# A change to a kernel

A Trainium2 kernel in raw Bass. Each change is traced through the code before it is run; then its result is given, and at the end why.

## The inputs

From the reference program:

~~~python
kernel_name = 'mk_adaln_d2_jaxref_r8_d8c63c'
~~~

The reference program's inputs, by name, type and shape:

~~~text
L0_attn_x: float32 [16, 256, 128]
L0_attn_Wattn: float32 [128, 384]
L0_attn_battn: float32 [384]
L0_attn_Wproj: float32 [128, 128]
L0_attn_bproj: float32 [128]
L0_attn_embk: float32 [128, 8]
L0_attn_embv: float32 [128, 8]
L0_ffn_gate_w: float32 [128, 8]
L0_ffn_c_fc: float32 [8, 128, 512]
L0_ffn_fc_bias: float32 [8, 1, 512]
L0_ffn_c_proj: float32 [8, 512, 128]
L0_ffn_proj_bias: float32 [8, 1, 128]
L0_c: float32 [16, 128]
L0_wmod: float32 [128, 768]
L1_attn_wq: float32 [128, 128]
L1_attn_bq: float32 [128]
L1_attn_wk: float32 [128, 128]
L1_attn_bk: float32 [128]
L1_attn_wv: float32 [128, 128]
L1_attn_bv: float32 [128]
L1_attn_wo: float32 [128, 128]
L1_attn_bo: float32 [128]
L1_attn_wi1: float32 [64, 128]
L1_attn_bi1: float32 [64]
L1_attn_wi2: float32 [1, 64]
L1_attn_bi2: float32 [1]
L1_ffn_Wr: float32 [128, 8]
L1_ffn_br: float32 [8]
L1_ffn_Wi: float32 [8, 128, 512]
L1_ffn_bi: float32 [8, 512]
L1_ffn_Wg: float32 [8, 128, 512]
L1_ffn_bg: float32 [8, 512]
L1_ffn_Wo: float32 [8, 512, 128]
L1_ffn_bo: float32 [8, 128]
L1_ffn_gamma: float32 [8, 128]
L1_ffn_beta: float32 [8, 128]
L1_c: float32 [16, 128]
L1_wmod: float32 [128, 768]
~~~

## The kernel

This version passes the check below. Parts that the changes do not touch are left out, as marked.

~~~python
from contextlib import ExitStack
import concourse.bass as bass
from concourse import mybir
ALU = mybir.AluOpType
ACT = mybir.ActivationFunctionType
AX = mybir.AxisListType
F32 = mybir.dt.float32
I32 = mybir.dt.int32
U32 = mybir.dt.uint32
P = 128
B, T, C, H = 16, 256, 128, 16
HD = C // H
NTOK = B * T
NT = NTOK // P
CH = 512
NCH = NTOK // CH
# ... lines 17 to 24 left out
E = 8
def view(ap, offset, dims):
    return bass.AP(ap.tensor, ap.offset + offset, [list(ap.ap[0])] + dims)
# ... lines 28 to 31 left out
def phase_semaphore(nc, k, name):
# ... lines 33 to 47 left out
def norm_phase(nc, k, name, layer, which, beside, r=None):
    shift_i, scale_i = 3 * which, 3 * which + 1
    with ExitStack() as ctx:
        def sb(n, s, dt=F32):
            return ctx.enter_context(nc.sbuf_tensor(n + name, s, dt))
        def sem(n):
            return phase_semaphore(nc, k, n + name)
        stats = sb("stats", [P, NT, 6])
        moments = sb("moments", [P, NT, 2])
        std, rstd, shift = sb("std", [P, NT]), sb("rstd", [P, NT]), sb("shift", [P, NT])
# ... lines 58 to 67 left out
        block = ctx.enter_context(nc.Block())
# ... lines 69 to 103 left out
        def _(dve):
            for n in range(NCH + 1):
                if n < NCH:
                    dve.wait_ge(turned, n + 1)
                    for j in range(4):
                        m = dve.bn_stats(stats[:, 4 * n + j, :], ps_in[:, n % 3, j * P:(j + 1) * P])
                    m.then_inc(stats_ready, 1)
                    dve.wait_ge(stats_ready, n + 1)
                    dve.nop(nofuse=True)
                    for j in range(4):
                        m = dve.bn_aggr(moments[:, 4 * n + j, :], stats[:, 4 * n + j, :])
                    m.then_inc(var_ready, 1)
                if n >= 1:
                    c = n - 1
                    dve.wait_ge(std_ready, c + 1)
                    dve.reciprocal(rstd[:, 4 * c:4 * c + 4], std[:, 4 * c:4 * c + 4]).then_inc(rstd_ready, 1)
                    dve.wait_ge(rstd_ready, c + 1)
                    if c % 2:
                        dve.scalar_tensor_tensor(out=shift[:, 4 * c:4 * c + 4], in0=moments[:, 4 * c:4 * c + 4, 0], scalar=-1.0,
                                                 in1=rstd[:, 4 * c:4 * c + 4], op0=ALU.mult, op1=ALU.mult).then_inc(shift_ready, 1)
                        continue
                    wait(dve, back, c - 2)
                    for j in range(4):
                        t = 4 * c + j
                        m = dve.tensor_scalar(normed[:, c % 3, j * P:(j + 1) * P], ps_in[:, c % 3, j * P:(j + 1) * P],
                                              moments[:, t, 0:1], rstd[:, t:t + 1], ALU.subtract, ALU.mult)
                    m.then_inc(norm_dve, 1)
        @block.scalar
        def _(act):
# ... lines 133 to 159 left out
            if r:
                act.wait_ge(logit_ready, NCH)
                act.activation(r.logits[:, :, :], ps_logit[:, 0:NT * E].rearrange("p (t e) -> p t e", e=E),
# ... lines 163 to 172 left out
def spread(sp, a, b, paced=None):
    for z in range(2):
        for t in range(TB):
# ... lines 176 to 178 left out
            sp.dma_start(a.q_spread[at:at + HD, b % 2, :, :],
                         bass.AP(a.q_dram.tensor, 64 * z * NTOK + b * T, [[NTOK, HD], [HD * NTOK, 8], [1, T]])
# ... lines 181 to 190 left out
def open_phase(nc, d, k, a):
    with ExitStack() as ctx:
        def sb(n, s, dt=F32):
            return ctx.enter_context(nc.sbuf_tensor(n, s, dt))
        def sem(n):
            return phase_semaphore(nc, k, n)
        x_rows = sb("x_rows", [P, NT, C])
# ... lines 198 to 203 left out
        stats = sb("stats0", [P, NT, 6])
        moments = sb("moments0", [P, NT, 2])
        std, rstd, shift = sb("std0", [P, NT]), sb("rstd0", [P, NT]), sb("shift0", [P, NT])
# ... lines 207 to 214 left out
        x_in = [sem(f"x_in{i}") for i in range(NCH)]
# ... lines 216 to 226 left out
        block = ctx.enter_context(nc.Block())
        @block.sync
        def _(sp):
            def rows(n):
                sp.dma_start(x_rows[:, 4 * n:4 * n + 4, :],
                             d["x"].rearrange("(n p) c -> p n c", p=P)[:, 4 * n:4 * n + 4, :]).then_inc(x_in[n], 16)
# ... lines 233 to 241 left out
            sp.dma_start(bv[:, :], bass.AP(d["L0_attn_battn"].tensor, 2 * C, [[0, P], [1, C]])).then_inc(w_in, 16)
            sp.dma_start(a.far[:, 0:1], bass.AP(d["L0_attn_embk"].tensor, (NREL - 1) * HD, [[0, H], [1, HD], [1, 1]]),
# ... lines 244 to 249 left out
            for line, emb in ((a.ek_line, d["L0_attn_embk"]), (a.ev_line, d["L0_attn_embv"])):
                sp.dma_start(line[0:NREL, :], bass.AP(emb.tensor, 0, [[0, NREL], [1, HD]])).then_inc(line_out, 16)
                sp.dma_start(line[NREL:2 * NREL, :], emb[:, :]).then_inc(line_out, 16)
                sp.dma_start(line[2 * NREL:REL_W, :],
                             bass.AP(emb.tensor, (NREL - 1) * HD, [[0, REL_W - 2 * NREL], [1, HD]])).then_inc(line_out, 16)
            sp.wait_ge(line_out, 16 * 6)
            for line, skew in ((a.ek_line, a.ek_skew), (a.ev_line, a.ev_skew)):
                sp.dma_start(bass.AP(skew.tensor, 0, [[SKEW_W + HD, P], [1, SKEW_W]]),
                             bass.AP(line.tensor, 0, [[0, P], [1, SKEW_W]])).then_inc(skew_out, 16)
# ... lines 259 to 263 left out
            sp.dma_start(ek_wide[:, :], bass.AP(a.ek_skew.tensor, NREL * HD,
                                                [[SKEW_W, P], [1, (T + 2 * TB) * HD]])).then_inc(table_in, 16)
            sp.dma_start(a.ev[:, :], bass.AP(a.ev_skew.tensor, NREL * HD, [[SKEW_W, P], [1, T * HD]])).then_inc(table_in, 16)
# ... lines 267 to 317 left out
        def _(pe):
            def rows_in(n):
                pe.wait_ge(x_in[n], 16)
# ... lines 321 to 343 left out
            rows_in(0)
# ... lines 345 to 348 left out
            rows_in(1)
# ... lines 350 to 357 left out
            for i in range(NCH + 2):
                if 2 <= i < NCH:
                    rows_in(i)
# ... lines 361 to 410 left out
        def _(dve):
            step = Chain(dve, dve_step)
            def chunk_stats(n):
                dve.wait_ge(x_in[n], 16)
# ... lines 415 to 481 left out
def rel_attention_phase(nc, k, a):
    with ExitStack() as ctx:
        def sb(n, s, dt=F32):
            return ctx.enter_context(nc.sbuf_tensor(n, s, dt))
        def sem(n):
            return phase_semaphore(nc, k, n)
# ... lines 488 to 502 left out
        y_done, inv_copied, y_ready, projd, gated, added = (sem(n) for n in ("y_done", "inv_copied", "y_ready", "projd", "gated", "added"))
        summed, inv_ready, inv_spread, inv_turned = (sem(n) for n in ("summed", "inv_ready", "inv_spread", "inv_turned"))
        block = ctx.enter_context(nc.Block())
        PAIRS = NP * B
        STEPS = PAIRS + NP + 1
        def exists(m):
            return 0 <= m < PAIRS
# ... lines 510 to 515 left out
        def store(m, ch):
            return 0 if m % NP < 2 else 1 + ch
# ... lines 518 to 526 left out
        def _(sp):
            for b in range(2, B):
                if b % 2 == 0:
                    sp.wait_ge(a.q_out[b // 2], 16)
                sp.wait_ge(a.rel_ready, b - 1)
                spread(sp, a, b, score)
        @block.gpsimd
        def _(pool):
# ... lines 535 to 540 left out
            def add(b):
                pool.wait_ge(gated, b + 1)
# ... lines 543 to 565 left out
        def _(pe):
# ... lines 567 to 600 left out
            def rel_values(m):
# ... lines 602 to 604 left out
                for w in range(4):
                    for ch in range(len(chunks(m))):
                        for g in range(4):
                            u = 2 * (w % 2) + g // 2
                            t0 = PAIR * j + 16 * w + 4 * g - P * ch
                            x = pe.matmul(ps_r[rows(g), 64 * w:64 * (w + 1)], a.ev[:, HD * t0:HD * (t0 + 4)],
                                          view(probT[:, store(m, ch), 0, (2 * j + w // 2) % 4, :], u * QUADRANT + 4 * (g % 2),
# ... lines 612 to 614 left out
            def values(b, half):
                pe.wait_ge(copied, turns(NP * b + 2 * half + 2))
                pe.wait_ge(v_ready, b + 1)
                if half == 0:
                    wait(pe, gated, b)
# ... lines 620 to 641 left out
            def project(b):
                pe.wait_ge(y_ready, b + 1)
                pe.matmul(ps_y[:, 0, :], a.wproj[:, :], y_T[:, b % 2, :], start=True, stop=True).then_inc(projd, 1)
            for m in range(STEPS):
                b, j = place(m)
                tail = 1 <= b <= B
                if exists(m):
                    scores(m)
                if j == 0:
                    if b >= 2:
                        fold(b - 2, (3,))
                    if exists(m - 1):
# ... lines 654 to 657 left out
                elif j == 1:
                    if tail:
                        values(b - 1, 0)
                    if exists(m - 1):
                        turn(m - 1, 0)
                        turn(m - 1, 1)
                elif j == 2:
                    if exists(m - 1):
# ... lines 666 to 669 left out
                else:
                    if exists(m - 1):
# ... lines 672 to 674 left out
                    if exists(m - 1):
# ... lines 676 to 678 left out
                if exists(m - 1):
                    rel_values(m - 1)
        @block.vector
        def _(dve):
# ... lines 683 to 706 left out
            def normalize(b):
# ... lines 708 to 711 left out
                dve.tensor_tensor(y_T[:, b % 2, :], ps_y[:, 0, :], inv_y[:, :], ALU.mult).then_inc(y_ready, 1)
            dve.memset(probT[:, 0, :, :, :], 0.0)
            dve.memset(probT[:, 2, :, :, :], 0.0).then_inc(low_clear, 1)
            for m in range(STEPS):
                b, j = place(m)
                if exists(m - 2):
                    mask(m - 2)
                if exists(m):
# ... lines 720 to 722 left out
                if exists(m - 1):
# ... lines 724 to 727 left out
        def _(act):
            def exp(m):
                act.wait_ge(subbed, m + 1)
                p_ = split(prob[:, m % 2, 0, :], m)
                act.activation(p_, p_, ACT.Exp).then_inc(expd, 1)
            def copy(m, s):
                j = m % NP
                t = turns(m) + s * len(chunks(m))
                for ch, ks in chunks(m):
                    act.wait_ge(turned, t + 1)
                    act.activation(probT[0:ks, store(m, ch), :, (2 * j + s) % 4, :],
                                   ps_t[0:ks, t % 2, :].rearrange("p (g c) -> p g c", g=GROUPS), ACT.Copy).then_inc(copied, 1)
                    t += 1
            def gate(b):
                act.wait_ge(projd, b + 1)
                wait(act, added, b - 1)
                act.activation(upd[:, b % 2, :], ps_y[:, 0, :], ACT.Identity, scale=k.mod[:, 0, 2, b:b + 1],
                               bias=a.gate_bias[:, b:b + 1]).then_inc(gated, 1)
            act.wait_ge(low_clear, 1)
            for m in range(STEPS):
                b, j = place(m)
                if exists(m - 1):
                    copy(m - 1, 0)
                    copy(m - 1, 1)
                if exists(m):
                    exp(m)
                if j == 0 and b >= 2:
                    gate(b - 2)
KEPT = max(1, int(T * 0.3))
def sparse_loads(sp, d, a):
# ... lines 758 to 766 left out
    sp.dma_start(a.bi2[:, :], bass.AP(d["L1_attn_bi2"].tensor, 0, [[0, P], [1, 1]]),
                 allow_slow_non_contiguous=True).then_inc(a.w_in, 16)
    for i, name in enumerate(("bk", "bv")):
        sp.dma_start(a.bkv[:, i * C:(i + 1) * C],
                     bass.AP(d["L1_attn_" + name].tensor, 0, [[0, P], [1, C]])).then_inc(a.w_in, 16)
    sp.wait_ge(a.w_in, 16 * 12)
TINY = 2.0 ** -126
def middle_phase(nc, k, r, a):
    with ExitStack() as ctx:
        def sb(n, s, dt=F32):
            return ctx.enter_context(nc.sbuf_tensor(n, s, dt))
        def sem(n):
            return phase_semaphore(nc, k, n)
# ... lines 780 to 782 left out
        before = sb("before", [P, 2, T])
        got, rows_in = r.got, r.rows_in
        part = sb("part", [P, 3, 4, C])
        both = sb("both", [P, 2, 4, C])
        stats = sb("stats1", [P, NT, 6])
        moments = sb("moments1", [P, NT, 2])
        std, rstd, shift = sb("std1", [P, NT]), sb("rstd1", [P, NT]), sb("shift1", [P, NT])
# ... lines 790 to 793 left out
        imp_col = sb("imp_col", [P, NT])
# ... lines 795 to 803 left out
        turned, stats_ready, var_ready, std_ready = sem("turned_m"), sem("stats_ready_m"), sem("var_ready_m"), sem("std_ready_m")
        rstd_ready, shift_ready, norm_done = sem("rstd_ready_m"), sem("shift_ready_m"), sem("norm_done_m")
        back, h_ready, const_ready = sem("back_m"), sem("h_ready_m"), sem("const_ready_m")
        w_turned, w_copied, wi2_ready, pool_step = sem("w_turned1"), sem("w_copied1"), sem("wi2_ready"), sem("pool_step_m")
        q_ready, kv_ready, hid_ready, imp_ready = sem("q_ready1"), sem("kv_ready1"), sem("hid_ready1"), sem("imp_ready1")
        q_copied, kv_copied, hid_copied, imp_copied = sem("q_copied1"), sem("kv_copied1"), sem("hid_copied1"), sem("imp_copied1")
        col_turned, col_ready, ranked, bq_ready = sem("col_turned"), sem("col_ready"), sem("ranked"), sem("bq_ready")
        block = ctx.enter_context(nc.Block())
# ... lines 812 to 824 stand in the diff
            step(pool.memset(a.head_mask[:, :], 1.0))
            for p in range(4):
                m = a.head_mask[4 * HD * p:4 * HD * (p + 1), :]
                step(pool.affine_select(out=m, in_=m, compare_op=ALU.is_ge, fill=0.0, base=0,
                                        pattern=[[-HD, 4]], channel_multiplier=1))
                step(pool.affine_select(out=m, in_=m, compare_op=ALU.is_ge, fill=0.0, base=HD - 1,
# ... lines 831 to 836 stand in the diff
                pe.wait_ge(both_ready, 4 * (n + 1))
                wait(pe, added, n)
                for j in range(4):
                    m = pe.transpose(ps_c[:, j * P:(j + 1) * P], both[:, n % 2, j, :], k.ident[:, :])
                m.then_inc(combined, 1)
            def to_rows(n):
                pe.wait_ge(added, n + 1)
                wait(pe, norm_done, n - 1)
# ... lines 845 to 892 left out
                    columns(i - 4)
                if chunk(i - 3):
                    keys_values(i - 3, 0)
                    importance(i - 3)
                if chunk(i):
                    combine(i)
                if chunk(i - 3):
                    keys_values(i - 3, 1)
# ... lines 901 to 907 stand in the diff
                    act.activation(part[:, n % 3, j, :], got[:, 0, t, :], ACT.Copy, scale=r.weight[:, t:t + 1]).then_inc(part_ready, 1)
            def deviation(n):
                act.wait_ge(var_ready, n + 1)
                act.activation(std[:, 4 * n:4 * n + 4], moments[:, 4 * n:4 * n + 4, 1], ACT.Sqrt,
                               bias=k.eps[:, 0:1]).then_inc(std_ready, 1)
            def normalize(n):
                act.wait_ge(shift_ready, n + 1)
                wait(act, back, n - 1)
# ... lines 916 to 960 left out
        def _(dve):
# ... lines 962 to 979 left out
            def weigh(n):
                wait(dve, combined, n - 1)
                for j in range(4):
                    t = 4 * n + j
                    dve.wait_ge(part_ready, t + 1)
                    dve.scalar_tensor_tensor(out=both[:, n % 2, j, :], in0=got[:, 1, t, :], scalar=r.weight[:, NT + t:NT + t + 1],
# ... lines 986 to 998 left out
            def rank(n):
                dve.wait_ge(col_turned, n + 1)
                if n == 0:
                    dve.wait_ge(const_ready, 1)
# ... lines 1003 to 1032 left out
def sparse_attention_phase(nc, k, a):
    with ExitStack() as ctx:
        def sb(n, s, dt=F32):
            return ctx.enter_context(nc.sbuf_tensor(n, s, dt))
        def sem(n):
            return phase_semaphore(nc, k, n)
# ... lines 1039 to 1051 left out
        selected, gathered, k_ready, v_ready = sem("selected"), sem("gathered"), sem("k_ready4"), sem("v_ready4")
        score, maxed, subbed, expd, summed = (sem(n) for n in ("score1", "maxed1", "subbed1", "expd1", "summed1"))
        turned, copied, inv_ready, inv_spread = (sem(n) for n in ("turned1", "copied1", "inv_ready1", "inv_spread1"))
        y_done, inv_copied, y_ready, projd = (sem(n) for n in ("y_done1", "inv_copied1", "y_ready1", "projd1"))
        gated, added, cleared = sem("gated1"), sem("added1"), sem("cleared1")
        block = ctx.enter_context(nc.Block())
        k_at, v_at = 0, P
        ROUNDS = 2 * B
        def exists(m):
            return 0 <= m < ROUNDS
# ... lines 1062 to 1064 left out
        def _(pe):
            def gather(b):
# ... lines 1067 to 1075 left out
                m.then_inc(gathered, 1)
# ... lines 1077 to 1092 left out
            def values(b, heads):
                pe.wait_ge(copied, 8 * (b + 1))
                pe.wait_ge(v_ready, b + 1)
                wait(pe, gated, b)
# ... lines 1097 to 1105 left out
            def project(b):
                pe.wait_ge(y_ready, b + 1)
                pe.matmul(ps_y[:, 0, :], a.wo_T[:, :], y_T[:, b % 2, :], start=True, stop=True).then_inc(projd, 1)
            gather(0)
            for m in range(ROUNDS + 3):
                b, u = m // 2, m % 2
                if exists(m):
# ... lines 1113 to 1115 left out
                if exists(m - 1):
# ... lines 1117 to 1119 left out
                if exists(m - 1):
# ... lines 1121 to 1127 left out
        def _(dve):
            def spread(b):
                dve.wait_ge(gathered, b + 1)
# ... lines 1131 to 1147 left out
            def normalize(b):
                dve.wait_ge(inv_copied, b + 1)
                dve.tensor_tensor(y_T[:, b % 2, :], ps_y[:, 0, :], inv_y[:, :], ALU.mult).then_inc(y_ready, 1)
            spread(0)
            for m in range(ROUNDS + 3):
                b, u = m // 2, m % 2
                if exists(m):
# ... lines 1155 to 1157 left out
                if exists(m - 1):
# ... lines 1159 to 1164 left out
        def _(act):
# ... lines 1166 to 1183 left out
            def gate(b):
                act.wait_ge(projd, b + 1)
                wait(act, added, b - 1)
                act.activation(upd[:, b % 2, :], ps_y[:, 0, :], ACT.Identity, scale=k.mod[:, 1, 2, b:b + 1],
                               bias=a.gate_bias[:, b:b + 1]).then_inc(gated, 1)
            act.wait_ge(cleared, 1)
            split_values(0)
            for m in range(ROUNDS + 3):
# ... lines 1192 to 1194 left out
                if exists(m - 1):
                    copy(m - 1, (0, 1))
                    copy(m - 1, (2, 3))
                if exists(m):
# ... lines 1199 to 1204 left out
        def _(pool):
            def choose(b):
                wait(pool, gathered, b - 1)
                for ch in range(2):
                    m = pool.tensor_scalar(select[:, b % 2, ch, :], a.places[:, :], a.rank[:, 2 * b + ch:2 * b + ch + 1], None,
                                           ALU.is_equal)
                m.then_inc(selected, 1)
            def widen(b):
                pool.wait_ge(inv_ready, b + 1)
                wait(pool, y_done, b - 1)
                pool.tensor_copy(inv_wide[:, b % 2, :, :, :].rearrange("p u h e -> p (u h) e"),
                                 view(row_inv[:, b % 2, 0, :], 0, [[1, 2 * H], [0, HD]])).then_inc(inv_spread, 1)
            def add(b):
                pool.wait_ge(gated, b + 1)
                xs = k.xT[:, b * T:(b + 1) * T]
                pool.tensor_tensor(xs, xs, upd[:, b % 2, :], ALU.add).then_inc(added, 1)
            choose(0)
            pool.memset(v_diag[:, :, :, :], 0.0).then_inc(cleared, 1)
            choose(1)
            for b in range(B + 2):
                if b >= 1 and b + 1 < B:
                    choose(b + 1)
                if 1 <= b <= B:
                    widen(b - 1)
                if b >= 2:
                    add(b - 2)
TOPK = 2
FF = 4 * C
FK = FF // P
CAPACITY = int(1.25 * NTOK * TOPK / E)
XS = 2 * P
MAXH = NTOK // P
SC = NTOK * TOPK // P + E - 1
PAIR_TILES = (SC - E) // 2
XTILES = PAIR_TILES + SC - 2 * PAIR_TILES
def halves(j):
    return 2 if j < PAIR_TILES else 1
def first_half(j):
    return 2 * min(j, PAIR_TILES) + max(j - PAIR_TILES, 0)
KT = TOPK * NT
def route_tables(nc, k, r, name, gate_w, gate_b, weights):
    r.w_in, r.const_ready, pool_step = (phase_semaphore(nc, k, n + name) for n in ("w_in", "const_ready", "pool_step"))
# ... lines 1247 to 1249 left out
    def beside(block):
        @block.sync
        def _(sp):
            sp.dma_start(r.w[:, :], gate_w).then_inc(r.w_in, 16)
            if gate_b is not None:
                sp.dma_start(r.bias[:, :], bass.AP(gate_b.tensor, 0, [[0, P], [1, E]])).then_inc(r.w_in, 16)
            for f, (_, b) in enumerate(weights.fc):
                sp.dma_start(r.fc_biases[:, :, f, :], b.rearrange("e (p f) -> p e f", p=P)).then_inc(r.tables_in, 16)
            for i, t in enumerate(weights.rows):
                sp.dma_start(r.out_rows[:, i, :, :], bass.AP(t.tensor, 0, [[0, P], [1, E * C]])).then_inc(r.tables_in, 16)
            for n in range(NCH):
                sp.wait_ge(r.rows_copied, n + 1)
                sp.dma_start(k.h_dram.rearrange("(n p) c -> p n c", p=P)[:, 4 * n:4 * n + 4, :],
                             r.rows[:, 4 * n:4 * n + 4, :]).then_inc(r.h_stored, 16)
        @block.gpsimd
        def _(pool):
            step = Chain(pool, pool_step)
            def count(out, pattern, base=0, channel_multiplier=0):
                step(pool.iota(out, pattern, base=base, channel_multiplier=channel_multiplier,
                               allow_small_or_imprecise_dtypes=True))
            step(pool.memset(r.earlier[:, :], 1.0))
            step(pool.affine_select(out=r.earlier[:, :], in_=r.earlier[:, :], compare_op=ALU.is_gt, fill=0.0, base=0,
                                    pattern=[[1, P]], channel_multiplier=-1))
            count(r.prio[:, :], [[-1, E]], base=E)
            count(r.steps[:, :, :], [[0, E], [P, MAXH]])
            count(r.lane[:, :], [[1, P]])
            count(r.column[:, :], [[1, SC]])
            count(r.choice_id[:, :], [[P, KT]], base=1, channel_multiplier=1)
            count(r.slot_id[:, :], [[P, SC]], base=TOPK * NTOK + 1, channel_multiplier=1)
            count(r.tile_no[:, 0:PAIR_TILES, :], [[2, PAIR_TILES], [0, E]])
            count(r.tile_no[:, PAIR_TILES:XTILES, :], [[1, XTILES - PAIR_TILES], [0, E]], base=2 * PAIR_TILES)
            pool.sem_inc(r.const_ready, 1)
    return beside
def route_phase(nc, k, r, name, biased, capacity):
    with ExitStack() as ctx:
        def sb(n, s, dt=F32):
            return ctx.enter_context(nc.sbuf_tensor(n + name, s, dt))
        def sem(n):
            return phase_semaphore(nc, k, n + name)
        logit = r.logits
        hit = sb("hit", [P, TOPK, NT, E])
        eq = sb("eq", [P, NT, E])
        top = sb("top", [P, TOPK, NT])
        best = sb("best", [P, NT])
        gap = sb("gap", [P, NT])
        total = sb("total", [P, KT, E])
        upto = sb("upto", [P, KT, E])
        rank = sb("rank_e", [P, KT, E])
        ranked = sb("ranked_e", [P, KT, E])
        keep = sb("keep", [P, KT])
        need = sb("need", [P, E])
        pairs_i, odd_i = sb("pairs_i", [P, E], I32), sb("odd_i", [P, E], I32)
        pairs, odd = sb("pairs", [P, E]), sb("odd", [P, E])
        past, past_odd = sb("past", [P, E]), sb("past_odd", [P, E])
        bound, top_half = sb("bound", [P, E]), sb("top_half", [P, 1])
        start, last = sb("start", [P, E]), sb("last", [P, E])
        late = sb("late", [P, KT, E])
        past_all = sb("past_all", [P, XTILES])
# ... lines 1308 to 1314 stand in the diff
        owner = sb("owner", [P, SC])
        token_f, second, free = sb("token_f", [P, SC]), sb("second", [P, SC]), sb("free", [P, SC])
        ps = ctx.enter_context(nc.psum_tensor("ps_route" + name, [P, 3, CH], F32))
        bias, prio, earlier, steps, tile_no = r.bias, r.prio, r.earlier, r.steps, r.tile_no
        lane, column, choice_id, slot_id = r.lane, r.column, r.choice_id, r.slot_id
        dve_step = sem("dve_step")
        gap_ready, exp_ready, hit_ready, prefix_ready = sem("gap_ready"), sem("exp_ready"), sem("hit_ready"), sem("prefix_ready")
        slot_ready = sem("slot_ready")
        lane_ready, column_ready, placed = sem("lane_ready"), sem("column_ready"), sem("placed")
        block = ctx.enter_context(nc.Block())
        @block.sync
        def _(sp):
            sp.wait_ge(r.h_stored, 16 * NCH)
        @block.gpsimd
        def _(pool):
            pool.wait_ge(slot_ready, 1)
            for n in range(0, KT, 2):
                wait(pool, placed, n - 7)
                pool.tensor_scalar(column_hit[:, n % 8, :], column[:, :], part_f[:, 0, n:n + 1], choice_id[:, n:n + 1],
                                   ALU.is_equal, ALU.mult).then_inc(column_ready, 1)
        @block.tensor
        def _(pe):
            pe.wait_ge(r.const_ready, 1)
            pe.wait_ge(hit_ready, 1)
            h = hit[:, :, :, :].rearrange("p c t e -> p (c t e)")
            pe.matmul(ps[:, 0, :], earlier[:, :], h, start=True, stop=True)
            pe.matmul(ps[:, 1, :], k.ones[:, :], h, start=True, stop=True).then_inc(prefix_ready, 1)
            for n in range(KT):
                pe.wait_ge(lane_ready, n + 1)
                if n % 2 == 0:
                    pe.wait_ge(column_ready, n // 2 + 1)
                pe.matmul(ps[:, 2, 0:SC], lane_hit[:, n % 8, :], column_hit[:, n % 8, :], start=n == 0,
                          stop=n == KT - 1).then_inc(placed, 1)
        @block.scalar
        def _(act):
            act.wait_ge(gap_ready, 1)
            act.activation(gap[:, :], gap[:, :], ACT.Exp).then_inc(exp_ready, 1)
        @block.vector
        def _(dve):
            step = Chain(dve, dve_step)
            def over_e(v, n=NT):
                return view(v, 0, [[1, n], [0, E]])
            def for_all(v, n=NT):
                return view(v, 0, [[0, n], [1, E]])
            dve.wait_ge(r.logits_ready, 1)
            dve.wait_ge(r.const_ready, 1)
# ... lines 1361 to 1363 left out
            for c in range(TOPK):
# ... lines 1365 to 1377 left out
            for e in range(E):
                m = dve.tensor_tensor_scan(view(upto[:, :, :], e, [[E, KT]]), k.ones[:, 0:KT],
                                           view(total[:, :, :], e, [[E, KT]]), 0.0, ALU.mult, ALU.add)
# ... lines 1381 to 1383 left out
            step(dve.tensor_tensor(more[:, :, :], view(upto[:, KT - 1, :], 0, [[1, E], [0, MAXH]]), steps[:, :, :], ALU.is_gt))
# ... lines 1385 to 1403 left out
            step(dve.tensor_tensor(late[:, :, :], rank[:, :, :], for_all(bound[:, :], KT), ALU.is_ge))
            step(dve.tensor_tensor(late[:, :, :], late[:, :, :], for_all(last[:, :], KT), ALU.mult))
            step(dve.tensor_tensor(rank[:, :, :], rank[:, :, :], for_all(start[:, :], KT), ALU.add))
            step(dve.tensor_tensor(rank[:, :, :], rank[:, :, :], late[:, :, :], ALU.add))
            step(dve.tensor_tensor(ranked[:, :, :], rank[:, :, :], hits, ALU.mult))
            step(dve.tensor_reduce(slot[:, :], ranked[:, :, :], AX.X, ALU.add))
            step(dve.tensor_copy(slot_i[:, :], slot[:, :]))
            step(dve.tensor_scalar(part_i[:, 0, :], slot_i[:, :], P.bit_length() - 1, None, ALU.logical_shift_right))
            step(dve.tensor_scalar(part_i[:, 1, :], slot_i[:, :], P - 1, None, ALU.bitwise_and))
            step(dve.tensor_copy(part_f[:, :, :], part_i[:, :, :]))
            dve.sem_inc(slot_ready, 1)
            for n in range(KT):
# ... lines 1416 to 1422 left out
            reached = view(late[:, 0, :], 0, [[E, XTILES], [1, E]])
            step(dve.tensor_scalar(past_all[:, :], view(at, 0, [[E, XTILES]]), top_half[:, 0:1], -float(E), ALU.is_ge, ALU.mult))
            step(dve.tensor_tensor(reached, at, for_all(past[:, :], XTILES), ALU.is_ge))
            step(dve.tensor_tensor(at, at, for_all(past_odd[:, :], XTILES), ALU.is_ge))
# ... lines 1427 to 1432 left out
            step(dve.reciprocal(r.weight[:, 0:NT], best[:, :]))
            step(dve.tensor_tensor(r.weight[:, NT:KT], r.weight[:, 0:NT], gap[:, :], ALU.mult))
# ... lines 1435 to 1437 left out
            dve.wait_ge(placed, KT)
            step(dve.tensor_copy(owner[:, :], ps[:, 2, 0:SC]))
# ... lines 1440 to 1447 left out
UNROLL = 4
LEAD = 2
def choice_rows(sp, k, r, n):
    for c in range(TOPK):
        first = c * NT + 4 * n
        sp.dma_start(r.got[:, c, 4 * n:4 * n + 4, :],
                     k.y_dram.rearrange("(n p) c -> p n c", p=P)[:, first:first + 4, :]).then_inc(r.rows_in[n], 16)
def expert_phase(nc, k, r, name, weights, gated, ahead):
# ... lines 1456 to 1458 left out
    with ExitStack() as ctx:
        def sb(n, s, dt=F32):
            return ctx.enter_context(nc.sbuf_tensor(n + name, s, dt))
        def sem(n):
            return phase_semaphore(nc, k, n + name)
        fc = sb("fc", [P, UNROLL, nf, FF])
        proj = sb("proj", [P, UNROLL, FK, C])
        fc_bias = sb("fc_bias", [P, UNROLL, nf * FK])
        fc_biases, out_rows, tables_in = r.fc_biases, r.out_rows, r.tables_in
        x_rows = sb("x_rows", [P, UNROLL, 2, C])
        x_T = sb("x_T", [P, 2, XS])
        act1 = sb("act1", [P, 2, FK, XS])
        act2 = sb("act2", [P, 2, FK, XS]) if gated else None
        y = sb("y", [P, UNROLL, 2, C])
# ... lines 1473 to 1475 left out
        if gated:
# ... lines 1477 to 1485 left out
        w_in = [sem(f"w_in{i}_") for i in range(UNROLL)]
        x_in = [sem(f"x_in{i}_") for i in range(UNROLL)]
        x_turned, x_copied, fc_ready, act_ready = sem("x_turned"), sem("x_copied"), sem("fc_ready"), sem("act_ready")
        g_ready, out_ready, out_read, y_ready = sem("g_ready"), sem("out_ready"), sem("out_read"), sem("y_ready")
        stored = [sem(f"stored{i}_") for i in range(UNROLL)]
        block = ctx.enter_context(nc.Block())
        def exists(j):
            return 0 <= j < XTILES
# ... lines 1494 to 1520 stand in the diff
                slot, w = n % UNROLL, P * halves(n)
                pe.wait_ge(w_in[slot], 16 * nw * count(n))
                pe.wait_ge(x_copied, n + 1)
                for g in range(2):
                    for l in range(nf):
                        wait(pe, act_ready, 2 * nf * (n - 1) + g * nf + l + 1)
                        for f in (2 * g, 2 * g + 1):
                            m = pe.matmul(ps_h[:, l, g, f % 2, 0:w], fc[:, slot, l, f:FF:FK], x_T[:, slot % 2, 0:w],
                                          start=True, stop=True)
# ... lines 1530 to 1536 stand in the diff
                m.then_inc(x_turned, 1)
            def second_layer(j):
                s = j % UNROLL
                pe.wait_ge(g_ready if gated else act_ready, 2 * j + 2)
                wait(pe, out_read if gated else y_ready, j - 1)
                for h in range(halves(j)):
                    for f in range(FK):
# ... lines 1544 to 1546 left out
            for j in range(-2, XTILES):
                if exists(j + 1):
                    first_layer(j + 1)
                if exists(j + 2):
                    turn(j + 2)
                if exists(j):
                    second_layer(j)
        @block.scalar
        def _(act):
            for n in range(-1, XTILES + 1):
                if exists(n):
                    slot, w = n % UNROLL, P * halves(n)
                    for g in range(2):
                        for l in range(nf):
                            act.wait_ge(fc_ready, 2 * nf * n + g * nf + l + 1)
                            wait(act, out_ready, n - 1)
                            out = (act1, act2)[l]
                            for f in (2 * g, 2 * g + 1):
                                m = act.activation(out[:, slot % 2, f, 0:w], ps_h[:, l, g, f % 2, 0:w],
                                                   ACT.Tanh if l else ACT.Gelu, scale=0.5 if l else 1.0,
                                                   bias=fc_bias[:, slot, l * FK + f:l * FK + f + 1])
                            m.then_inc(act_ready, 1)
                n = n + 1
                if exists(n):
                    act.wait_ge(x_turned, n + 1)
                    wait(act, fc_ready, 2 * nf * (n - 1))
                    act.activation(x_T[:, n % 2, 0:P * halves(n)], ps_x[:, 0:P * halves(n)], ACT.Copy).then_inc(x_copied, 1)
        @block.vector
        def _(dve):
            dve.wait_ge(tables_in, 16 * (nf + nr))
            if gated:
                dve.tensor_scalar(fc_biases[:, :, 1, :], fc_biases[:, :, 1, :], 0.5, None, ALU.mult).then_inc(halved, 1)
            def gate(n, g):
                slot, w = n % 2, P * halves(n)
                dve.wait_ge(act_ready, 4 * n + 2 * g + 2)
                a1 = act1[:, slot, 2 * g:2 * g + 2, 0:w]
                dve.scalar_tensor_tensor(out=a1, in0=act2[:, slot, 2 * g:2 * g + 2, 0:w], scalar=1.0, in1=a1,
                                         op0=ALU.add, op1=ALU.mult).then_inc(g_ready, 1)
            def rows(j):
                e = dve.value_load(r.expert[0:1, bass.ds(j, 1)], min_val=0, max_val=E - 1)
                return [view(out_rows[:, i, bass.ds(e, 1), :], 0, [[1, C]]) for i in range(nr)]
            def each(row, j):
                return view(row, 0, [[0, halves(j)], [1, C]])
            def y_free(j):
                wait(dve, stored[j % UNROLL], 16 * moved(j - UNROLL))
                dve.nop(nofuse=True)
            def finish(j):
                s = j % UNROLL
# ... lines 1595 to 1597 left out
                dve.tensor_tensor(y[:, s, 0:halves(j), :], ps_o[:, s % 2, 0:P * halves(j)].rearrange("p (h c) -> p h c", c=C),
                                  each(out_b, j), ALU.add).then_inc(y_ready, 1)
            def residual(j, out_b):
                s = j % UNROLL
                n = halves(j)
# ... lines 1603 to 1618 left out
            def normalize(j, gamma, beta):
                s = j % UNROLL
                dve.wait_ge(inv_ready, j + 1)
                y_free(j)
                for h in range(halves(j)):
# ... lines 1624 to 1627 left out
                for h in range(halves(j)):
                    m = dve.scalar_tensor_tensor(out=y[:, s, h, :], in0=y[:, s, h, :], scalar=inv_std[:, s % 2, h:h + 1],
                                                 in1=beta, op0=ALU.mult, op1=ALU.add)
                m.then_inc(y_ready, 1)
            for j in range(-1, XTILES):
                if gated:
                    if exists(j):
                        out_b, gamma, beta = rows(j)
                    if exists(j + 1):
                        gate(j + 1, 0)
                    if exists(j):
                        residual(j, out_b)
                    if exists(j + 1):
                        gate(j + 1, 1)
                    if exists(j):
                        normalize(j, gamma, beta)
                elif exists(j):
                    finish(j)
        @block.gpsimd
        def _(pool):
            if gated:
                pool.memset(exponent[:, :], -0.5).then_inc(exponent_ready, 1)
                pool.wait_ge(exponent_ready, 1)
            def gather(j):
                slot = j % UNROLL
                for h in range(halves(j)):
                    c = first_half(j) + h
                    pool.indirect_dma_start(out=x_rows[:, slot, h, :], out_offset=None, in_=k.h_dram,
                                            in_offset=bass.IndirectOffsetOnAxis(ap=r.token[:, c:c + 1], axis=0)).then_inc(x_in[slot], 16)
            def scatter(j):
                slot = j % UNROLL
                pool.wait_ge(y_ready, j + 1)
                pool.nop(nofuse=True)
                for h in range(halves(j)):
                    c = first_half(j) + h
                    pool.indirect_dma_start(out=k.y_dram, out_offset=bass.IndirectOffsetOnAxis(ap=r.dest[:, c:c + 1], axis=0),
                                            in_=y[:, slot, h, :], in_offset=None).then_inc(stored[slot], 16)
# ... lines 1665 to 1671 stand in the diff
                    pool.tensor_tensor(inv_std[:, j % 2, 0:halves(j)], moments[:, j % 2, 0:halves(j), 1], exponent[:, 0:halves(j)], ALU.pow).then_inc(inv_ready, 1)
                if exists(j + UNROLL):
                    pool.wait_ge(x_turned, j + 1)
                    if gated:
                        pool.wait_ge(out_read, j + 1)
                    pool.nop(nofuse=True)
                    gather(j + UNROLL)
def final_phase(nc, d, k, r):
    with ExitStack() as ctx:
        def sb(n, s, dt=F32):
            return ctx.enter_context(nc.sbuf_tensor(n, s, dt))
        def sem(n):
            return phase_semaphore(nc, k, n)
        got, rows_in = r.got, r.rows_in
        part = sb("part_f", [P, 3, 4, C])
        both = sb("both_f", [P, 2, 4, C])
# ... lines 1688 to 1691 left out
        turned, copied, stored = sem("turned_f"), sem("copied_f"), sem("stored_f")
        block = ctx.enter_context(nc.Block())
# ... lines 1694 to 1696 left out
        def _(pe):
            def combine(n):
                pe.wait_ge(both_ready, 4 * (n + 1))
                wait(pe, added, n - 1)
                for j in range(4):
                    m = pe.transpose(ps_c[:, n % 2, j * P:(j + 1) * P], both[:, n % 2, j, :], k.ident[:, :])
                m.then_inc(combined, 1)
            def to_rows(n):
                pe.wait_ge(added, n + 1)
                wait(pe, copied, n - 1)
                for j in range(4):
                    t = 4 * n + j
                    m = pe.transpose(ps_r[:, n % 2, j * P:(j + 1) * P], k.xT[:, t * P:(t + 1) * P], k.ident[:, :])
                m.then_inc(turned, 1)
            for i in range(NCH + 1):
                if chunk(i):
                    combine(i)
                if chunk(i - 1):
                    to_rows(i - 1)
        @block.scalar
        def _(act):
            def weigh(n):
                act.wait_ge(rows_in[n], 16 * TOPK)
                wait(act, both_ready, 4 * (n - 2))
                for j in range(4):
                    t = 4 * n + j
                    act.activation(part[:, n % 3, j, :], got[:, 0, t, :], ACT.Copy, scale=r.weight[:, t:t + 1]).then_inc(part_ready, 1)
            for i in range(NCH + 2):
                if chunk(i):
                    weigh(i)
                if chunk(i - 2):
                    act.wait_ge(turned, i - 1)
                    act.activation(rows[:, i - 2, :], ps_r[:, i % 2, :], ACT.Copy).then_inc(copied, 1)
        @block.vector
        def _(dve):
            def weigh(n):
                wait(dve, combined, n - 1)
                for j in range(4):
                    t = 4 * n + j
                    dve.wait_ge(part_ready, t + 1)
                    dve.scalar_tensor_tensor(out=both[:, n % 2, j, :], in0=got[:, 1, t, :], scalar=r.weight[:, NT + t:NT + t + 1],
                                             in1=part[:, n % 3, j, :], op0=ALU.mult, op1=ALU.add).then_inc(both_ready, 1)
            def add(n):
                dve.wait_ge(combined, n + 1)
                for s in range(2):
                    b = 2 * n + s
                    xs = k.xT[:, b * T:(b + 1) * T]
                    m = dve.scalar_tensor_tensor(out=xs, in0=ps_c[:, n % 2, s * T:(s + 1) * T], scalar=k.mod[:, 1, 5, b:b + 1],
                                                 in1=xs, op0=ALU.mult, op1=ALU.add)
                m.then_inc(added, 1)
            for i in range(NCH + 1):
                if chunk(i):
                    weigh(i)
                if chunk(i - 1):
                    add(i - 1)
        @block.sync
        def _(sp):
            for n in range(LEAD, NCH):
                choice_rows(sp, k, r, n)
            out = d["out"].rearrange("(n p) c -> p n c", p=P)
            for n in range(NCH):
                sp.wait_ge(copied, n + 1)
                sp.dma_start(out[:, 4 * n:4 * n + 4, :], rows[:, n, :].rearrange("p (j c) -> p j c", j=4)).then_inc(stored, 16)
            sp.wait_ge(stored, 16 * NCH)
def experts(nc, d, k, name, layer, gate_w, gate_b, capacity, weights, gated, ahead, then):
    with ExitStack() as ctx:
        def sb(n, s, dt=F32):
# ... lines 1764 to 1769 stand in the diff
            def tb(n, s):
                return early.enter_context(nc.sbuf_tensor(n + name, s, F32))
            k.hT = tb("hT", [P, NTOK])
            r.w, r.bias, r.prio, r.earlier = tb("gate_w", [P, E]), tb("gate_b", [P, E]), tb("prio", [P, E]), tb("earlier", [P, P])
            r.steps, r.tile_no = tb("steps", [P, E, MAXH]), tb("tile_no", [P, XTILES, E])
            r.lane, r.column = tb("lane", [P, P]), tb("column", [P, SC])
            r.choice_id = tb("choice_id", [P, KT])
            r.slot_id = tb("slot_id", [P, SC])
            r.rows, r.logits = tb("h_rows", [P, NT, C]), tb("logit", [P, NT, E])
            norm_phase(nc, k, "_n" + name, layer, 1, route_tables(nc, k, r, name, gate_w, gate_b, weights), r)
            route_phase(nc, k, r, name, gate_b is not None, capacity)
        r.got = sb("got", [P, TOPK, NT, C])
        r.rows_in = [phase_semaphore(nc, k, f"rows_in{n}_" + name) for n in range(NCH)]
        expert_phase(nc, k, r, "_x" + name, weights, gated, ahead)
# ... lines 1784 to 1790 left out
def layers_between(nc, d, k):
    with ExitStack() as ctx:
        def sb(n, s, dt=F32):
            return ctx.enter_context(nc.sbuf_tensor(n, s, dt))
        a = Place()
        a.qT, a.kv = sb("qT1", [P, NTOK]), sb("kv1", [P, NT, 2 * C])
        a.wo_T, a.bo, a.gate_bias = sb("wo_T", [P, C]), sb("bo1", [P, 1]), sb("gate_bias1", [P, B])
        a.rank, a.places = sb("rank", [P, NT]), sb("places", [P, KEPT])
        a.head_mask = sb("head_mask1", [P, 4])
        with ExitStack() as early:
# ... lines 1801 to 1806 left out
            a.w_in = phase_semaphore(nc, k, "w_in1")
# ... lines 1808 to 1824 left out
def build(nc, d):
    with ExitStack() as ctx:
        def sb(n, s, dt=F32):
            return ctx.enter_context(nc.sbuf_tensor(n, s, dt))
# ... lines 1829 to 1834 left out
        k.y_dram = nc.dram_tensor("y_dram", (TOPK * NTOK + SC * P, C), F32, kind="Internal").ap()
# ... lines 1836 to 1838 left out
def layer0_attention(nc, d, k):
    with ExitStack() as ctx:
        def sb(n, s, dt=F32):
            return ctx.enter_context(nc.sbuf_tensor(n, s, dt))
# ... lines 1843 to 1848 left out
        a.qT, a.kT, a.v = sb("qT0", [P, NTOK]), sb("kT0", [P, NTOK]), sb("v0", [P, NT * C])
# ... lines 1850 to 1854 left out
        a.row_no, a.row_part, a.row_t = sb("row_no", [P, 1], I32), sb("row_part", [P, 2], I32), sb("row_t", [P, 1])
# ... lines 1856 to 1890 left out
~~~

## The check

Each version is built for the chip and then run in the instruction-level simulator with its race detector on. The run must end, and the outputs must be finite and agree with the reference within bounds. A version can fail by a data race, a semaphore race, a deadlock, NaN or inf, wrong values, a read of memory that it has not written, or a refusal by the build. The simulator fills memory that was never written with NaN and refuses most reads of bytes that still belong to an earlier tile.

## Change 1, to the kernel above

~~~diff
--- before.py
+++ after.py
@@ -812,13 +812,18 @@
         STEPS = NCH + 5
         def chunk(n):
             return 0 <= n < NCH
-        @block.sync
-        def _(sp):
-            for n in range(LEAD, NCH):
-                choice_rows(sp, k, r, n)
         @block.gpsimd
         def _(pool):
             step = Chain(pool, pool_step)
+            def pull(n):
+                for j in range(4):
+                    for c in range(TOPK):
+                        t = 4 * n + j
+                        pool.indirect_dma_start(out=got[:, c, t, :], out_offset=None, in_=k.y_dram[0:SC * P, :],
+                                                in_offset=bass.IndirectOffsetOnAxis(ap=r.slot[:, c * NT + t:c * NT + t + 1], axis=0)
+                                                ).then_inc(rows_in[n], 16)
+            for n in range(3):
+                pull(n)
             step(pool.memset(before[:, :, :], -TINY))
             step(pool.affine_select(out=before[:, :, :], in_=before[:, :, :], compare_op=ALU.is_gt, fill=0.0, base=0,
                                     pattern=[[P, 2], [-1, T]], channel_multiplier=1))
@@ -831,6 +836,8 @@
                                         pattern=[[HD, 4]], channel_multiplier=-1))
             pool.iota(a.places[:, :], [[1, KEPT]], base=0, channel_multiplier=0,
                       allow_small_or_imprecise_dtypes=True).then_inc(const_ready, 1)
+            for n in range(3, NCH):
+                pull(n)
         @block.tensor
         def _(pe):
             def combine(n):
@@ -901,7 +908,7 @@
         @block.scalar
         def _(act):
             def weigh(n):
-                act.wait_ge(rows_in[n], 16 * TOPK)
+                act.wait_ge(rows_in[n], 16 * 4 * TOPK)
                 wait(act, both_ready, 4 * (n - 2))
                 for j in range(4):
                     t = 4 * n + j
@@ -1308,7 +1315,7 @@
         more = sb("more", [P, E, MAXH])
         slot = sb("slot_f", [P, KT])
         tile_e = sb("tile_e", [P, XTILES])
-        slot_i, part_i = sb("slot_i", [P, KT], I32), sb("part_i", [P, 2, KT], I32)
+        slot_i, part_i = r.slot, sb("part_i", [P, 2, KT], I32)
         part_f = sb("part_f", [P, 2, KT])
         lane_hit = sb("lane_hit", [P, 8, P])
         column_hit = sb("column_hit", [P, 8, SC])
@@ -1494,27 +1501,42 @@
         def count(j):
             return j // UNROLL + 1
         def moved(j):
+            if not gated:
+                return count(j) if j >= 0 else 0
             return sum(halves(i) for i in range(j % UNROLL, j + 1, UNROLL)) if j >= 0 else 0
+        def gathered(j):
+            return sum(halves(i) for i in range(j % UNROLL, j + 1, UNROLL))
         @block.sync
         def _(sp):
             if gated:
                 sp.wait_ge(halved, 1)
             else:
                 sp.wait_ge(tables_in, 16 * (nf + nr))
+            def store(j):
+                c, h = first_half(j), halves(j)
+                sp.wait_ge(y_ready, j + 1)
+                sp.dma_start(k.y_dram[c * P:(c + h) * P, :].rearrange("(h p) c -> p h c", p=P),
+                             y[:, j % UNROLL, 0:h, :]).then_inc(stored[j % UNROLL], 16)
             for j in range(XTILES):
                 s = j % UNROLL
                 wait(sp, out_ready, j - UNROLL + 1)
+                if not gated and exists(j - UNROLL):
+                    store(j - UNROLL)
                 e = sp.value_load(r.expert[0:1, j:j + 1], min_val=0, max_val=E - 1)
                 for f, (w, _) in enumerate(weights.fc):
                     sp.dma_start(fc[:, s, f, :], w[bass.ds(e, 1), :, :].rearrange("o p f -> (o p) f")).then_inc(w_in[s], 16)
                 sp.dma_start(proj[:, s, :, :], weights.proj[bass.ds(e, 1), :, :].rearrange("o (p f) c -> (o p) f c", p=P)).then_inc(w_in[s], 16)
                 sp.dma_start(fc_bias[:, s, :], fc_biases[:, bass.ds(e, 1), :, :]).then_inc(w_in[s], 16)
+            if not gated:
+                for j in range(XTILES - UNROLL, XTILES):
+                    store(j)
             if ahead:
                 ahead(sp)
             for i in range(UNROLL):
                 sp.wait_ge(stored[i], 16 * moved(XTILES - 1 - (XTILES - 1 - i) % UNROLL))
-            for n in range(LEAD):
-                choice_rows(sp, k, r, n)
+            if gated:
+                for n in range(LEAD):
+                    choice_rows(sp, k, r, n)
         @block.tensor
         def _(pe):
             def first_layer(n):
@@ -1530,7 +1552,7 @@
                         m.then_inc(fc_ready, 1)
             def turn(n):
                 slot = n % UNROLL
-                pe.wait_ge(x_in[slot], 16 * moved(n))
+                pe.wait_ge(x_in[slot], 16 * gathered(n))
                 wait(pe, x_copied, n)
                 for h in range(halves(n)):
                     m = pe.transpose(ps_x[:, h * P:(h + 1) * P], x_rows[:, slot, h, :], k.ident[:, :])
@@ -1665,7 +1687,7 @@
             for j in range(UNROLL):
                 gather(j)
             for j in range(XTILES + 1):
-                if exists(j - 1):
+                if gated and exists(j - 1):
                     scatter(j - 1)
                 if gated and exists(j):
                     pool.wait_ge(var_ready, j + 1)
@@ -1764,6 +1786,7 @@
             return ctx.enter_context(nc.sbuf_tensor(n + name, s, dt))
         r = Place()
         r.weight, r.expert = sb("weight", [P, KT]), sb("expert", [P, XTILES], I32)
+        r.slot = sb("slot", [P, KT], I32)
         r.token, r.dest = sb("token", [P, SC], I32), sb("dest", [P, SC], I32)
         r.fc_biases, r.out_rows = sb("fc_biases", [P, E, len(weights.fc), FK]), sb("out_rows", [P, len(weights.rows), E, C])
         with ExitStack() as early:
~~~

### Trace

1. The diff by hunk.
 - Middle phase, sync and gpsimd: the `choice_rows` loop on sync goes. `pull(n)` on Pool fills `got[:, c, t, :]` by indirect DMA from `k.y_dram[0:SC * P, :]`, indexed by `r.slot`, and increments `rows_in[n]`.
 - Middle phase, after the iota: pulls for chunks 3 to 7.
 - Middle phase, `weigh`: the wait becomes `16 * 4 * TOPK`.
 - Route phase: `slot_i` is now `r.slot`, I32 `[P, 64]`.
 - Expert phase, sync: `moved` for the ungated case is `count(j)`. `gathered` keeps the old sum. `store(j)` writes y to `y_dram`. The leading `choice_rows` run only if gated.
 - Expert phase, tensor: `turn` waits on `gathered(n)`.
 - Expert phase, gpsimd: `scatter` runs only if gated.
 - `experts`: `r.slot` is allocated beside `r.token`.

2. Constants. NTOK = 4096, NT = 32, KT = 64, NCH = 8, SC = 64 + 7 = 71. PAIR_TILES = 63 // 2 = 31 and XTILES = 31 + 9 = 40. Tiles 0 to 30 have two halves and tiles 31 to 39 have one, so 62 + 9 = 71 columns. `y_dram` has 8192 + 9088 = 17280 rows, and the slice `[0:9088]` lies inside it.

3. Are all rows that a pull may read written? `store(j)` covers rows `c*P` to `(c+h)*P` with `c = first_half(j)`. Tile 0 writes 0..255, tile 30 writes columns 60 and 61, tile 31 column 62, and tile 39 column 70, rows 8960..9087. In the loop, j = 4 stores tile 0 and j = 39 stores tile 35; the tail stores 36 to 39. All 40 tiles are stored once, with no gap, including free slots, which still run through the expert.

4. Is the row number the same as the slot? Route takes `slot_i` shifted right by 7 as the column compared by `column_hit`, and `slot_i` and 127 as the lane part. The matmul forms `ps[:, 2, 0:SC]` from `lane_hit` and `column_hit`, and that becomes `owner`, lane by column. The lines that fill `lane_hit` are left out; with its lane part, slot s sits at partition s & 127 of column s >> 7. `gather` puts column c's tokens in `x_rows[:, slot, h, :]`, and y keeps that place. The store's `"(h p) c -> p h c"` sends partition p, half h to row (c + h)·128 + p, which is s. Base zero is confirmed by `column` being an iota from 0.

5. Is the index column right? `hit` is `[P, TOPK, NT, E]`, so the flat choice is c·32 + t, and `choice_id` counts P per column. `r.slot[:, c * NT + t]` agrees; the last is 32 + 31 = 63. `r.weight[:, NT + t]` uses the same layout. Every pair gets a place, since `SC` is sized for all 8192 pairs plus E − 1 partial tiles. Lines 1361 to 1403 are partly left out, but their resulting slot already fed the placement.

6. Does `r.slot` live long enough? It is allocated in `experts` before the `early` stack, beside `r.weight`, which the middle phase also reads. DVE writes it by `step(dve.tensor_copy(slot_i[:, :], slot[:, :]))` in the route block, two blocks before Pool reads it. The printed later lines only read `slot_i`. It is int32, `[P, 1]` per DMA, the same form as `r.token[:, c:c + 1]`. Its 256 bytes leave the route allocation and stay through later phases; the growth is small and the total cannot be formed.

7. Store against y. `finish(j)` increments `y_ready` on the DVE add that writes y; `store(j)` waits `y_ready >= j + 1`. Reuse: `y_free(j)` waits `stored[j % 4] >= 16 * moved(j - 4)`. Whether `finish` calls it is in left-out lines 1595 to 1597, which the diff does not alter. For j = 4: 16·count(0) = 16, one store. For j = 20: count(16) = 5, so 80. For j = 39: count(35) = 9, so 144. One DMA of 16 per tile makes those exact, and a store into the same slot's semaphore follows the DVE wait for the former one. That heeds the Trainium skill's DMA page, which warns that when two DMAs in flight share a semaphore, the later one's early completions can fill the count before the earlier one has landed.

8. Can SP and DVE deadlock? At SP trip j = 8: wait `out_ready >= 5`, then `store(4)` waits `y_ready >= 5`. DVE `finish(4)` needs `stored[0] >= 16`, from `store(0)`, issued at trip 4. PE needs weights of tile 4, also issued at trip 4. Trip 39: `store(35)` needs `store(31)`, issued at trip 35. The tail needs `finish(39)`, whose weights went out at trip 39 and whose y slot is freed by `store(35)`. No cycle. PE's own `y_ready` wait of j − 1 is fed by DVE alone.

9. The final wait: for i = 0 the tile is 39 − 3 = 36, count 10, so 160; for i = 3 it is 39, count 10, 160. Ten stores per slot meet each. SP therefore leaves the block after all stores land, and the pulls in the next block are behind it.

10. The x side. Pool gathers still add 16 per half, so the old sum belongs there: n = 0 gives 32, n = 4 gives 64, and n = 39 sums tiles 3,7,...,27 (7 tiles, 14 halves) and 31, 35, 39 (3 halves), 17, so 272. The gather of j + 4 still waits `x_turned >= j + 1`, so `x_rows` is free. Removing `scatter` removes only Pool's `y_ready` wait; the stores now hold that wait.

11. Pulls. Each chunk issues 4·2 = 8 DMAs of 16, 128 in all, equal to the new wait. Nothing else increments that layer's `rows_in`, provided the layer is ungated: the old leading `choice_rows` are now under `if gated`, and the middle block's loop is gone. Is the layer before the middle phase the ungated one? The call is left out; `final_phase` still starts at LEAD, which fits the gated layer there. DVE reads `got[:, 1, t, :]` after `part_ready`, itself after ACT's wait, so both choices are covered.

12. Pool neighbours. The first pulls open the block with no wait to merge. Later pulls follow the iota, which writes `a.places`; besides `y_dram`, which they read, they touch only `got` and `r.slot`. No pull waits, so `const_ready` cannot be blocked. The pulls write distinct `got` places once. Does the ring fit? 64 pulls of 128 rows make 8192 descriptors of 16 bytes per side, 128 KiB, against 16 partitions × 16 KiB = 256 KiB for a ring by the Trainium skill's DMA and SBUF pages. It closes even with none drained.

13. The removed sync block: does the middle block need one? `sparse_attention_phase` issues from tensor, vector, scalar and gpsimd, and its printed body has no sync part. Would layer 1's scatters overwrite `y_dram` under a pull? ACT waits all eight `rows_in` before the middle block ends, so reads finish first. Layer 1's rows 0..8191 are rewritten by its own scatters before `choice_rows` reads them.

14. Forecast. No fault was found. The riskiest access is the indirect read of `y_dram` by slot; it is closed by `store(j)` covering all 71 columns and by SP's final waits of 160 on each `stored`. The remaining doubt is in the left-out call and in space. The version is expected to pass.

Verdict before the run: it passes the check (chance of passing: 88 in 100).

### Result

The version failed with a data race.

~~~text
RaceCondition: Serialization hazard (Pool instruction with Q7 core 2 reading SBUF partitions 32-47 then Pool instruction with Q7 core 0 reading SBUF partitions 32-47): the earlier instruction completes at semaphore $129 >= 128 and engine Pool has only waited for $129 >= 0 when the current instruction issues; two Q7 cores both reading, or both writing, the same 16 SBUF partitions at the same time can corrupt data and hang the Pool engine (seen on trn2 hardware). Make the Pool engine wait for the earlier instruction's completion before it issues the current one.
Earlier instruction:
I-14573 :  PL DMACopy out=[dt.float32@got_m0_set+4480:[[8192, 128], [1, 128]]] in=[dt.float32@y_dram_set:[[128, 9088], [1, 128]], dt.int32@slot_m0_set+35:[[64, 128], [1, 1]], R[Pool_last_index_14571]] queue=qPoolDynamic mode=Copy oob_is_err=True cce_op=AluOpType.bypass single_packet=False ant_dge_precooked=False  update:S[rows_in0__m0]+=16
Current instruction:
I-14632 :  PL TensorScalarAffineSelect wait:S[pool_step_m]>=5 out=[dt.float32@head_mask1_set+128:[[4, 32], [1, 4]]] in=[R[Pool_zero], dt.float32@head_mask1_set+128:[[4, 32], [1, 4]]] base=0 pattern=[[-8, 4]] channel_multiplier=1 compare_op=AluOpType.is_ge fill_value=nan  update:S[pool_step_m]++1
~~~

## Trying a fix

The earlier instruction is `pull(0)`'s last DMA: `slot_m0_set+35` is 32 + 3, and offset 4480 = 35·128 is `got[:, 1, 3, :]`. Its eighth increment brings `rows_in[0]` to 128; Pool has waited for 0. It covers all 128 partitions, so core 2 has 32-47. The current instruction is the first `affine_select` on `head_mask` for p = 1. It starts at partition 32, so core 0 has 32-47. Its `pool_step_m` wait of 5 covers memsets and selects, not DMAs. The added `for n in range(3)` set this off; p = 2 and 3 and `pull(1)`, `pull(2)` are exposed alike. Pulls and shifted selects need completion between them. The chain already drains the selects before the iota, so issuing all pulls after it needs no added wait. The later pulls already stand there.

~~~diff
--- before.py
+++ after.py
@@ -823,6 +823,4 @@
                                                 in_offset=bass.IndirectOffsetOnAxis(ap=r.slot[:, c * NT + t:c * NT + t + 1], axis=0)
                                                 ).then_inc(rows_in[n], 16)
-            for n in range(3):
-                pull(n)
             step(pool.memset(before[:, :, :], -TINY))
             step(pool.affine_select(out=before[:, :, :], in_=before[:, :, :], compare_op=ALU.is_gt, fill=0.0, base=0,
@@ -837,5 +835,5 @@
             pool.iota(a.places[:, :], [[1, KEPT]], base=0, channel_multiplier=0,
                       allow_small_or_imprecise_dtypes=True).then_inc(const_ready, 1)
-            for n in range(3, NCH):
+            for n in range(NCH):
                 pull(n)
         @block.tensor
~~~

No DMA of this block is in flight when the selects at partitions 32, 64 and 96 run, and the iota waits for the last of them. The iota and the pulls start at partition 0, so their cores agree. Each chunk still adds 128 to its own semaphore, and Pool waits on nothing that needs a pull. No space is added. What remains is a hidden fault: slot values from left-out routing lines, or the left-out phase order. Chance of passing: 84 in 100.

The patched version passed the check.

The run confirms that issuing all eight pulls after the shifted selects removes the hazard, and that the slot values hold; the patched version was not run on a chip. The patch cures the fault. It gives up the overlap of 24 early pulls with the constants. That the chain drains the last select rests on left-out lines of `Chain`, though the printed wait of 5 fits it. A Pool wait on `rows_in[0]` to `rows_in[2]` before p = 1 is another place to mend, not tried.

## Why change 1 failed

The deciding rule comes from the message: two Q7 cores must not both read, or both write, the same 16 partitions at once. The Trainium skill's GPSIMD page adds that consecutive Pool instructions are no barrier between cores.

On a chip. A chip is exposed too: the message records corruption and Pool hangs on trn2.

The original kernel had the same selects, but SP loaded the rows through `choice_rows`, so no indirect DMA was in flight on Pool beside them.

The trace in hindsight. Step 12 went wrong. Of the first pulls it asked only whether a wait could merge, "The first pulls open the block with no wait to merge", and it cleared the later ones because "they touch only `got` and `r.slot`". It did not ask which core serves which partitions in each instruction.

The printed code lets a reader ask that. With HD = 8, `4 * HD * p` starts the mask selects at 0, 32, 64 and 96, while every pull reads an index column from partition 0, and no line between `pull` and the selects waits on `rows_in`. The later pulls were safe, since they follow the shifted selects.

The ring sum in step 12 also counts only data descriptors. Completion descriptors, one per engine per side, add 64 · 16 · 16 bytes = 16 KiB to the 128 KiB, still under 256 KiB. Steps 2, 5, 7, 9 and 10 recount correctly, and the patched version passed with them unchanged. Step 14 named the `y_dram` read as the riskiest access, which was the wrong place.

To carry over. When an indirect DMA is put on Pool beside Pool compute, compare the start partition of its index operand with that of each operand which the Pool instructions before and after it read.
